# A change to a kernel

A Trainium2 kernel in raw Bass. Each change is traced through the code before it is run; then its result is given, and at the end why.

## The inputs

From the reference program:

~~~python
kernel_name = 'mk_decoder_postln_d1_seqx_r8_cbb2b7'
~~~

The reference program's inputs, by name, type and shape:

~~~text
x: float32 [32, 128, 128]
ctx_1024: float32 [32, 128, 128]
mask_Bx1xSxS2_bk1: bool [32, 1, 128, 128]
L0_attn_w_in: float32 [812, 128]
L0_attn_w_out: float32 [128, 256]
L0_attn_dt_bias: float32 [4]
L0_attn_D: float32 [4]
L0_xattn_Wq: float32 [128, 128]
L0_xattn_bq: float32 [128]
L0_xattn_Wk: float32 [128, 128]
L0_xattn_bk: float32 [128]
L0_xattn_Wv: float32 [128, 128]
L0_xattn_bv: float32 [128]
L0_xattn_Wo: float32 [128, 128]
L0_xattn_bo: float32 [128]
L0_ffn_gate_w: float32 [16, 128]
L0_ffn_gate_bias: float32 [16]
L0_ffn_Wg: float32 [16, 64, 128]
L0_ffn_Wu: float32 [16, 64, 128]
L0_ffn_Wd: float32 [16, 128, 64]
L0_ffn_Ws_g: float32 [128, 128]
L0_ffn_Ws_u: float32 [128, 128]
L0_ffn_Ws_d: float32 [128, 128]
~~~

## The kernel

This version passes the check below. Parts that the changes do not touch are left out, as marked.

~~~python
from contextlib import ExitStack
import concourse.bass as bass
from concourse import mybir
F32 = mybir.dt.float32
F32R = mybir.dt.float32r
BF16 = mybir.dt.bfloat16
U8 = mybir.dt.uint8
ALU = mybir.AluOpType
ACT = mybir.ActivationFunctionType
AX_X = mybir.AxisListType.X
P = 128
NSEQ = 32
GS = 4
NG = NSEQ // GS
GT = GS * P
D_INNER = 256
HEADS = 4
HD = D_INNER // HEADS
ROT = 32
PLAIN = P - ROT
SMALL = 3 * HEADS + ROT
O_Z, O_X, O_B, O_C, O_S = 0, 256, 512, 640, 768
A_FLOOR = 1e-4
LN_EPS = 1e-5
ROUND = 12582912.0
TWO_PI = 6.283185
NEG = -30000.0
# ... lines 28 to 34 stand in the diff
EXPERTS = 16
EI = 64
CHUNKS = EXPERTS * EI // P
NC = CHUNKS + 1
SCALE = 2.5
class Sem:
    def __init__(self, ctx, nc, name, n=1, by=1):
        self.sem = ctx.enter_context(nc.semaphore(name))
        self.n, self.by = n, by
    def prime(self, eng):
        eng.sem_inc(self.sem, 2 * self.n * self.by)
    def at(self, g, k=0):
        return (g * self.n + (2 * self.n + k + 1)) * self.by
class DmaSem:
    def __init__(self, ctx, nc, name, dmas=1):
        self.sem = [ctx.enter_context(nc.semaphore(f"{name}{k}")) for k in range(2)]
        self.step = 16 * dmas
    def prime(self, eng):
        for s in self.sem:
            eng.sem_inc(s, self.step)
    def at(self, g, par):
        return g * (self.step // 2) + self.step * (4 - par) // 2
def pairs(eng, group):
    with eng.Fori(0, NG // 2 - 1) as i:
        group(2 * i, 0, 2)
        group(2 * i + 1, 1, 2)
    group(NG - 2, 0, 1)
    group(NG - 1, 1, 0)
def ahead(eng, group):
    with eng.Fori(0, NG // 2 - 2) as i:
        group(2 * i, 0, 3)
        group(2 * i + 1, 1, 3)
    for left in range(3, -1, -1):
        group(NG - 1 - left, (NG - 1 - left) % 2, left)
def bc(ap, shape):
    return ap.to_broadcast(shape)
def residual_dve(dve, g, bank, other, normed, done, passed, res, stats, mv, times=1.0):
    dve.wait_ge(normed.sem, normed.at(g - 1, 3))
    dve.scalar_tensor_tensor(res[:, :, :], other, times, bank[:, :].rearrange("p (b d) -> p b d", b=GS), ALU.mult, ALU.add)\
        .then_inc(done.sem, 1)
    dve.wait_ge(done.sem, done.at(g, 0))
    for b in range(GS):
# ... lines 77 to 81 left out
def normalise_pool(pool, g, res_ready, done, res, mv, rstd, norm_c, out, out_free=None):
    pool.wait_ge(res_ready.sem, res_ready.at(g, 2 * GS))
    pool.tensor_tensor(rstd[:, :], mv[:, :, 1], norm_c[:, 0, :], ALU.add).then_inc(done.sem, 1)
    pool.tensor_tensor(res[:, :, :], res[:, :, :], bc(mv[:, :, 0:1], [P, GS, P]), ALU.subtract).then_inc(done.sem, 1)
# ... lines 86 to 95 left out
def projection_tensors(ctx, nc, t):
    def sb(name, shape, dt=F32):
        return ctx.enter_context(nc.sbuf_tensor(name, shape, dt))
    def sem(name, n=1):
        return Sem(ctx, nc, name, n)
# ... lines 101 to 103 left out
    a.cin = sb("cin", [P, 2, GT])
    a.c_hl, a.xT_hl = sb("c_hl", [P, 2, GT], F32R), sb("xT_hl", [P, 2, GT], F32R)
    a.part = sb("q_part", [P, 3, GT], BF16), sb("k_part", [P, 3, GT], BF16)
    a.rest = sb("rest", [P, 2, GT])
    a.dram = [nc.dram_tensor(n, (2, rows, P, GT), BF16, kind="Internal").ap() for n, rows in (("q_scratch", NP), ("k_scratch", 3))]
    a.first = sb("q_stack0", [P, XH // 2, GT], BF16), sb("k_stack0", [P, XH // 2, GT], BF16)
    a.ones = ctx.enter_context(nc.semaphore("k_stack0_ones"))
    a.mask8 = sb("mask8", [P, 2, KINDS * GT], U8)
    a.d_mask = DmaSem(ctx, nc, "mask_in")
    a.d_c, a.a_c, a.v_c = DmaSem(ctx, nc, "ctx_in"), sem("ctx_hi"), sem("ctx_lo")
    a.p_x, a.a_x, a.v_x = sem("x1T_mm"), sem("x1T_hi"), sem("x1T_lo")
    a.mm = sem("q_mm"), sem("k_mm")
# ... lines 116 to 119 left out
def context_hi(act, a, g, par):
    act.wait_ge(a.d_c.sem[par], a.d_c.at(g, par))
    act.wait_ge(a.mm[1].sem, a.mm[1].at(g - 1))
    act.activation(a.c_hl[:, 0, :], a.cin[:, par, :], ACT.Copy).then_inc(a.a_c.sem, 1)
def x1T_hi(act, a, g, bank):
    act.wait_ge(a.p_x.sem, a.p_x.at(g))
    act.wait_ge(a.mm[0].sem, a.mm[0].at(g - 1))
    act.activation(a.xT_hl[:, 0, :], bank[:, :], ACT.Copy).then_inc(a.a_x.sem, 1)
def context_lo(dve, a, g, par):
    dve.wait_ge(a.a_c.sem, a.a_c.at(g))
    dve.tensor_tensor(a.c_hl[:, 1, :], a.cin[:, par, :], a.c_hl[:, 0, :].bitcast(F32), ALU.subtract).then_inc(a.v_c.sem, 1)
def x1T_lo(dve, a, g, bank):
    dve.wait_ge(a.a_x.sem, a.a_x.at(g))
    dve.tensor_tensor(a.xT_hl[:, 1, :], bank[:, :], a.xT_hl[:, 0, :].bitcast(F32), ALU.subtract).then_inc(a.v_x.sem, 1)
# ... lines 134 to 137 left out
def part_second(act, a, g, which):
    act.wait_ge(a.dve[which].sem, a.dve[which].at(g))
    act.activation(a.part[which][:, 1, :], a.rest[:, which, :], ACT.Copy).then_inc(a.act[which].sem, 1)
def part_rest(dve, a, g, which, bank):
    dve.wait_ge(a.third[which].sem, a.third[which].at(g - 1))
    dve.wait_ge(a.act[which].sem, a.act[which].at(g, 0))
    dve.scalar_tensor_tensor(a.rest[:, which, :], bank[:, :], a.bqk[:, which:which + 1], a.part[which][:, 0, :],
                             ALU.add, ALU.subtract).then_inc(a.dve[which].sem, 1)
def part_third(pool, a, g, which):
    pool.wait_ge(a.act[which].sem, a.act[which].at(g, 1))
    pool.tensor_tensor(a.part[which][:, 2, :], a.rest[:, which, :], a.part[which][:, 1, :], ALU.subtract)\
# ... lines 149 to 151 left out
        mm = pe.transpose(bank[:, b * P:(b + 1) * P], src[:, b, :], t["ident32"][:, :])
    mm.then_inc(a.p_x.sem, 1)
def project(pe, a, g, which, bank):
    src, ready = ((a.xT_hl, a.v_x), (a.c_hl, a.v_c))[which]
    pe.wait_ge(ready.sem, ready.at(g))
    for n, (w, v) in enumerate(((0, 0), (0, 1), (1, 0))):
        mm = pe.matmul(bank[:, :], a.wqk_hl[:, which, w, :], src[:, v, :], start=(n == 0), stop=(n == 2))
    mm.then_inc(a.mm[which].sem, 1)
def store_parts(sp, a, g, par, which):
# ... lines 161 to 166 left out
    for r, n, p in PAIRS:
        sp.dma_start(a.dram[0][par, r:r + n].rearrange("r p t -> p r t"), bc(a.part[0][:, p, None, :], [P, n, GT]))\
# ... lines 169 to 181 left out
def mixer(nc, t, d, psum, a):
    with ExitStack() as ctx:
        def sb(name, shape, dt=F32):
            return ctx.enter_context(nc.sbuf_tensor(name, shape, dt))
        def sem(name, n=1, by=1):
            return Sem(ctx, nc, name, n, by)
# ... lines 188 to 195 left out
        after = sb("after", [P, P], F32R)
# ... lines 197 to 213 left out
        ang, whole, frac = sb("ang", [P, 2, GT]), sb("whole", [P, 2, GT]), sb("frac", [P, 2, GT])
        trig = sb("trig", [P, 2, GT])
# ... lines 216 to 232 left out
        c_rot = sb("c_rot", [P, 2, 2, 2, GT])
# ... lines 234 to 236 left out
        dve_passed = ctx.enter_context(nc.semaphore("mixer_dve_passed"))
# ... lines 238 to 249 left out
        def split_hi(act, g, par):
            act.wait_ge(s_y.sem, s_y.at(g - 2, 3))
            act.sem_inc(act_passed, 1)
            act.activation(xhl[:, par, 0, :, 1:], xT[:, bass.ds(g * GS, GS), :], ACT.Copy).then_inc(s_hi.sem, 1)
# ... lines 254 to 260 left out
        def fractions(dve, g):
# ... lines 262 to 264 left out
            for k in range(2):
                dve.wait_ge(s_whole.sem, s_whole.at(g, k))
                dve.wait_ge(s_trig.sem, s_trig.at(g - 1, k))
                dve.tensor_tensor(frac[:, k, :], ang[:, k, :], whole[:, k, :], ALU.subtract).then_inc(s_frac.sem, 1)
        def split_lo(dve, g, par):
            dve.wait_ge(s_hi.sem, s_hi.at(g))
            dve.tensor_tensor(xhl[:, par, 1, :, 1:], xT[:, bass.ds(g * GS, GS), :], xhl[:, par, 0, :, 1:].bitcast(F32),
                              ALU.subtract)\
# ... lines 273 to 282 left out
        def features(pe, g, par, cs):
            pe.wait_ge(s_lo.sem, s_lo.at(g))
            freed = [(s_ang, 0), (s_ang, 1), (s_prod, 1), (s_prod, 3), (s_prod, 4), (s_prod, 5)]
            for c in cs:
# ... lines 287 to 290 left out
                for n, (i, v) in enumerate(((0, 0), (0, 1), (1, 0))):
                    mm = pe.matmul(bank[0:m, :], w[:, i, :], xhl[:, par, v, :, 1:], start=(n == 0), stop=(n == 2))
                mm.then_inc(s_feat.sem, 1)
        def coefficients(pool, half):
# ... lines 295 to 302 left out
            pool.tensor_tensor(ngate[:, seqs, :], dt, gamma[:, seqs, :], ALU.subtract).then_inc(s_coef, 1)
            pool.wait_ge(s_coef, n + 5)
            pool.tensor_tensor(lo, dec, hi, ALU.subtract).then_inc(s_coef, 1)
# ... lines 306 to 312 left out
        with ExitStack() as c1:
# ... lines 314 to 336 left out
            def _(sp):
                sp.dma_start(w_in[:, :], d["w_inT"]).then_inc(s_win, 16)
                for g in range(NG):
                    sp.dma_start(xT[:, g * GS:(g + 1) * GS, :], d["xT"][:, g * GT:(g + 1) * GT]
# ... lines 341 to 346 left out
                sp.dma_start(a.cin[:, :, :], d["ctxT"][:, 0:2 * GT].rearrange("p (g t) -> p g t", t=GT)).then_inc(s_att, 16)
                sp.wait_ge(s_att, 9 * 16)
            @block.gpsimd
            def _(pool):
# ... lines 351 to 365 left out
                for k, value in enumerate((LN_EPS, -0.5)):
# ... lines 367 to 396 left out
            def _(act):
# ... lines 398 to 401 left out
                for half, seqs in enumerate(HALVES):
                    for g in range(half * NG // 2, (half + 1) * NG // 2):
                        act.wait_ge(s_mm, g + 1)
                        act.activation(small[:, g * GS:(g + 1) * GS, :], psum[g % 2][:, 0:GS * SMALL], ACT.Copy).then_inc(s_ev, 1)
# ... lines 406 to 416 left out
            def _(dve):
                steps = [0]
                def link(ins):
                    steps[0] += 1
                    ins.then_inc(s_dve, 1)
                    dve.wait_ge(s_dve, steps[0])
# ... lines 423 to 442 left out
                steps[0] += len(parts)
                dve.wait_ge(s_dve, steps[0])
                for w, src in parts:
                    dve.tensor_tensor(w[:, 1], src, w[:, 0].bitcast(F32), ALU.subtract).then_inc(s_dve, 1)
                steps[0] += len(parts)
                dve.wait_ge(s_att, 9 * 16)
                link(dve.tensor_copy(a.wqk_hl[:, :, 0, :], wqk[:, :, :]))
                dve.tensor_tensor(a.wqk_hl[:, :, 1, :], wqk[:, :, :], a.wqk_hl[:, :, 0, :].bitcast(F32), ALU.subtract)
                for half, seqs in enumerate(HALVES):
# ... lines 452 to 454 left out
                    assert steps[0] == BIASED[half], steps
# ... lines 456 to 471 left out
                    assert steps[0] == DONE[half], steps
                fractions(dve, 0)
        xres = sb("xres", [P, 2, GS, P])
        b_rot = sb("b_rot", [P, 2, 2, GT])
        plain = sb("plain", [PLAIN, 2, 2, 2, GT], F32R)
        tz = sb("tz", [P, 2, 2, GT])
# ... lines 478 to 482 left out
        y = sb("y", [P, 2, GT])
# ... lines 484 to 489 left out
        def _(sp):
# ... lines 491 to 493 left out
            for g in range(2):
                sp.dma_start(a.mask8[:, g, :].bitcast(mybir.dt.int32), d["mask"][:, g * GT:(g + 1) * GT])\
# ... lines 496 to 514 left out
        def _(act):
            for s in (a.a_c, a.a_x, *a.act):
                s.prime(act)
            def plain_hi(g, par):
                for k in range(2):
                    act.wait_ge(s_feat.sem, s_feat.at(g, 2 + k))
                    act.wait_ge(s_g.sem, s_g.at(g - 2, GS - 1))
                    act.activation(plain[:, par, k, 0, :], (P0, P1)[k][0:PLAIN, :], ACT.Copy).then_inc(s_hiz.sem, 1)
# ... lines 523 to 594 left out
        def _(dve):
            for s in (s_res, a.v_c, a.v_x, *a.dve):
# ... lines 597 to 607 left out
            def plain_lo(g, par):
                for k in range(2):
                    dve.wait_ge(s_hiz.sem, s_hiz.at(g, k))
                    dve.tensor_tensor(plain[:, par, k, 1, :], (P0, P1)[k][0:PLAIN, :], plain[:, par, k, 0, :].bitcast(F32),
                                      ALU.subtract).then_inc(s_prod.sem, 1)
# ... lines 613 to 679 left out
        def _(pe):
# ... lines 681 to 691 left out
            def tokens(par, b, shift):
                for n, (a, v) in enumerate(((0, 0), (0, 1), (1, 0))):
# ... lines 694 to 696 left out
            def scores(g, par, b):
# ... lines 698 to 700 left out
                for n, (a, v) in enumerate(((0, 0), (0, 1), (1, 0))):
# ... lines 702 to 710 left out
            def skip(g, par):
                for k in range(2):
                    pe.wait_ge(s_yg.sem, s_yg.at(g - 1, k))
                    for n, (a, v) in enumerate(((0, 0), (0, 1), (1, 0))):
# ... lines 715 to 768 left out
def attention(nc, t, d, psum, a, e):
# ... lines 770 to 772 left out
    with ExitStack() as ctx:
        def sb(name, shape, dt=F32):
            return ctx.enter_context(nc.sbuf_tensor(name, shape, dt))
        def sem(name, n=1, by=1):
            return Sem(ctx, nc, name, n, by)
        def raw(name):
            return ctx.enter_context(nc.semaphore(name))
# ... lines 780 to 786 left out
        q_stack, k_stack = ((first, sb(n, [P, XH // 2, GT], BF16)) for first, n in zip(a.first, ("q_stack1", "k_stack1")))
# ... lines 788 to 791 left out
        nmT = sb("nmT", [48, GT], BF16)
# ... lines 793 to 800 left out
        d_m = [DmaSem(ctx, nc, f"max_stacked{h}_", 2) for h in range(2)]
        d_ms = [DmaSem(ctx, nc, f"max_stored{h}_") for h in range(2)]
        m_dram = nc.dram_tensor("max_scratch", (2, 2, 48, 2 * P), BF16, kind="Internal").ap()
        g_mask = sem("mask_ready", GS)
        a_exp, a_mt = sem("prob_ready", 4 * GS), sem("nmT_ready", 2)
        p_x, v_x, (v_q, v_k) = a.p_x, a.v_x, a.dve
# ... lines 807 to 816 left out
        TT0, TT1, SS0, SS1, U0, U1, PF, PO = psum
# ... lines 818 to 822 left out
        def _(sp):
            for s in (d_xs, d_xs):
                s.prime(sp)
            def loads(g, par):
                sp.wait_ge(p_v.sem, p_v.at(g - 2))
                sp.dma_start(cin[:, par, :], d["ctxT"][:, bass.ds(g * GT, GT)]).then_inc(d_c.sem[par], 16)
# ... lines 829 to 831 left out
                sp.dma_start(mask8[:, par, :].bitcast(mybir.dt.int32), d["mask"][:, bass.ds(g * GT, GT)])\
# ... lines 833 to 855 left out
        def _(pool):
# ... lines 857 to 864 left out
                    pool.tensor_copy(mask[:, par, b, :, :].rearrange("p k t -> p (k t)"),
                                     mask8[:, par, b * KINDS * P:(b + 1) * KINDS * P]).then_inc(g_mask.sem, 1)
            def context_lo(g, par):
                pool.wait_ge(a.a_c.sem, a.a_c.at(g))
                pool.tensor_tensor(a.c_hl[:, 1, :], a.cin[:, par, :], a.c_hl[:, 0, :].bitcast(F32), ALU.subtract)\
                    .then_inc(a.v_c.sem, 1)
            def group(g, par, left):
                pool.wait_ge(v_res.sem, v_res.at(g - 1, 0))
                pool.tensor_tensor(xb[:, :, :], x1[:, bass.ds(g * GS, GS), :], bc(b_o[:, None, :], [P, GS, P]), ALU.add)\
                    .then_inc(g_x.sem, 1)
                if left >= 2:
                    masks(g + 2, par, (0,))
                    part_third(pool, a, g + 2, 1)
                    masks(g + 2, par, (1,))
                    part_third(pool, a, g + 2, 0)
                    masks(g + 2, par, (2, 3))
                if left == 3:
                    context_lo(g + 3, 1 - par)
                if left == 2:
                    load_weights(pool, d, e)
                if left == 1:
                    split_weights(pool, e)
                if left:
                    normalise_pool(pool, g, v_res, g_out, res, mv, rstd, norm_c, x2[:, bass.ds(g * GS, GS), :])
            pool.memset(zeros[:, :], 0.0).then_inc(g_init, 1)
            pool.wait_ge(g_init, 1)
            pool.affine_select(out=neg_i[:, :], in_=zeros[:, :], compare_op=ALU.not_equal, fill=MASKED, base=0,
                               pattern=[[1, P]], channel_multiplier=-1).then_inc(g_init, 1)
            masks(0, 0, range(GS))
            pool.memset(k_stack[1][:, :, :].bitcast(F32), TWO_ONES).then_inc(g_init, 1)
            pool.memset(v_d[:, 0], 0.0).then_inc(g_init, 1)
            pool.memset(v_d[:, 1], 0.0).then_inc(g_init, 1)
            pool.memset(ones_d[:, :], 0.0).then_inc(g_init, 1)
            normalise_pool(pool, NG - 1, t["x1_res"], x1_out, res, mv, rstd, norm_c, x1[:, NSEQ - GS:, :])
            pool.wait_ge(g_init, 6)
            pool.memset(ones_d[:, :].rearrange("p (i c) -> p i c", i=UNITS)[:, :, 0:P]
                        .rearrange("p i (c e) -> p i c e", e=4 * XD)[:, :, :, 0:XD], 1.0).then_inc(g_init, 1)
            masks(1, 1, range(GS))
            context_lo(2, 0)
            pool.wait_ge(x1_out.sem, x1_out.at(NG - 1, 3))
            pool.wait_ge(p_s.sem, p_s.at(0, 0))
            prepare_pool(pool, e, prob[:, 0, 0:2, :, :].rearrange("p u i (x y) -> p (u i) x y", x=2))
# ... lines 907 to 913 stand in the diff
                    act.wait_ge(p_t.sem, p_t.at(g, 4 * b + n))
                    act.wait_ge(p_u.sem, p_u.at(g, b - 2))
                    act.activation(prob[:, b % 2, ORDER[n], :, :], (TT0, TT1)[n % 2][:, :], ACT.Exp, scale=XD ** -0.5)\
                        .then_inc(a_exp.sem, 1)
            def store_max(g, par, half):
                act.wait_ge(p_mt.sem, p_mt.at(g, half))
                act.wait_ge(d_ms[half].sem[1 - par], d_ms[half].at(g - 1, 1 - par))
                tok = slice(half * 2 * P, half * 2 * P + 2 * P)
                act.activation(nmT[:, tok], PO[:, :].bitcast(BF16)[0:48, tok], ACT.Copy).then_inc(a_mt.sem, 1)
                act.wait_ge(a_mt.sem, a_mt.at(g, half))
                act.sem_inc(act_passed, 1)
                act.wait_ge(d_m[half].sem[par], d_m[half].at(g - 2, par))
                act.dma_start(m_dram[par, half], nmT[:, tok]).then_inc(d_ms[half].sem[par], 16)
            def stack_max(g, par, half):
                act.wait_ge(d_ms[half].sem[par], d_ms[half].at(g, par))
                tok = slice(half * 2 * P, half * 2 * P + 2 * P)
                for j in range(2):
                    row = 64 * j + NROW
                    act.dma_start(q_stack[par][row:row + 3, :, tok],
                                  m_dram[par, half, 24 * j:24 * j + 24, :].rearrange("(r c) t -> r c t", r=3))\
                        .then_inc(d_m[half].sem[par], 16)
            def group(g, par, left):
                exps(g, 0, 0)
                stack_max(g, par, 1)
                exps(g, 0, 1)
                if left >= 2:
                    x1T_hi(act, a, g + 2, PO)
                    part_first(act, a, g + 2, par, 1, PF)
                if not left:
                    act.wait_ge(e.steps, PREPARED)
                    x2T_hi(act, e, 0, 0)
                exps(g, 1, 0)
                if left >= 2:
                    part_second(act, a, g + 2, 1)
                exps(g, 1, 1)
                if left >= 2:
                    part_first(act, a, g + 2, par, 0, PF)
                if not left:
                    logit_tanh(act, e, 0)
                exps(g, 2, 0)
                if left >= 2:
# ... lines 955 to 972 left out
            act.wait_ge(e.steps, SPREAD)
            ahead(act, group)
        @block.vector
        def _(dve):
            dve.memset(e.open_[:, :, EXPERTS:], SENTINEL)
            for s in (v_v, v_norm, v_max, v_split, v_res, e.v_x, e.v_sc, e.v_grp, e.v_sel):
                s.prime(dve)
            def values(g, par, bank=PF):
# ... lines 981 to 994 left out
            def split_maxima(g, half):
# ... lines 996 to 1002 left out
                dve.tensor_tensor(of(nrest), of(nmax), part(0), ALU.subtract).then_inc(v_split.sem, 1)
# ... lines 1004 to 1006 left out
                dve.tensor_tensor(part(2), of(nrest), part(1), ALU.subtract).then_inc(v_split.sem, 1)
# ... lines 1008 to 1014 left out
            def group(g, par, left):
                if left:
                    maxima(g + 1, 0)
                if left >= 2:
                    x1T_lo(dve, a, g + 2, PO)
                    part_rest(dve, a, g + 2, 1, PF)
# ... lines 1021 to 1023 left out
                if left >= 2:
                    part_rest(dve, a, g + 2, 0, PF)
                if not left:
                    dve.wait_ge(e.steps, PREPARED)
# ... lines 1028 to 1055 left out
            values(0, 0, PF)
# ... lines 1057 to 1064 left out
        def _(pe):
            for s in (p_v, p_s, p_t, p_u, p_mt, p_o, e.p_x, e.p_l, e.p_c, e.p_u, e.p_w):
# ... lines 1067 to 1071 left out
            def x1T(g, par):
                pe.wait_ge(d_xs.sem[par], d_xs.at(g, par))
                pe.wait_ge(a_mt.sem, a_mt.at(g - 2, 1))
                transpose_x1(pe, a, t, xs[:, par], PO)
            def k_proj(g):
                pe.wait_ge(v_v.sem, v_v.at(g - 1, GS - 1))
                project(pe, a, g, 1, PF)
            def q_proj(g):
                pe.wait_ge(v_k.sem, v_k.at(g, 0))
                project(pe, a, g, 0, PF)
            def values(g, par):
                pe.wait_ge(v_q.sem, v_q.at(g, 0))
                project_v(g, par, PF)
# ... lines 1085 to 1108 left out
            def scoresT(g, par, b, p):
                pe.wait_ge(a_exp.sem, a_exp.at(g, 4 * b + 2 * p - 1))
                masked((TT0, TT1), par, b, 0)
                products((TT0, TT1), k_stack, q_stack, NROW + 3, par, b, p, p_t)
            def both(g, par, b, left, p):
                if p == 0:
                    pe.wait_ge(d_m[b // 2].sem[par], d_m[b // 2].at(g, par))
# ... lines 1116 to 1120 left out
            def weigh(g, par, b, k):
                bank = (U0, U1)[b % 2]
                if k == 0:
                    pe.wait_ge(a_exp.sem, a_exp.at(g, 4 * b + 3))
                    pe.wait_ge(v_v.sem, v_v.at(g, b))
                    if b == 0:
                        pe.wait_ge(v_res.sem, v_res.at(g - 1, 0))
                    pe.wait_ge(v_norm.sem, v_norm.at(g, 2 * b - 3))
                src = ones_d[:, :] if k else v_d[:, par, b, :]
                for i in range(4):
                    for u in range(UNITS):
                        mm = pe.matmul(bank[32 * u:32 * u + 32, k * P:(k + 1) * P], src[:, i * P + 32 * u:i * P + 32 * u + 32],
                                       prob[:, b % 2, u, i, :], start=(i == 0), stop=(i == 3), skip_group_check=True)
                if k:
                    mm.then_inc(p_u.sem, 1)
            def max_rows(g, half, freed):
                pe.wait_ge(v_split.sem, v_split.at(g, 4 * half + 3))
                pe.wait_ge(*freed)
                pe.sem_inc(pe_passed, 1)
                for b in range(2 * half, 2 * half + 2):
                    mm = pe.transpose(PO[:, :].bitcast(BF16)[0:48, b * P:(b + 1) * P],
                                      npart[:, b, :, :, :].rearrange("p j r c -> p (j r c)"), ident[:, :])
                mm.then_inc(p_mt.sem, 1)
            def output(g):
                pe.wait_ge(v_norm.sem, v_norm.at(g, 7))
                for b in range(GS):
                    mm = pe.matmul(U0[:, b * P:(b + 1) * P], ctxT[:, b, :], w_o[:, :], start=True, stop=True)
                mm.then_inc(p_o.sem, 1)
            def group(g, par, left):
                both(g, par, 0, left, 0)
                if left >= 2:
                    k_proj(g + 2)
                    x1T(g + 2, par)
                both(g, par, 0, left, 1)
                if not left:
                    pe.wait_ge(e.steps, PREPARED)
                    pe.wait_ge(g_out.sem, g_out.at(0, 3))
                    pe.wait_ge(v_v.sem, v_v.at(g, GS - 1))
                    transpose_x2(pe, e, x2[:, 0:GS, :])
                both(g, par, 1, left, 0)
                weigh(g, par, 0, 0)
                both(g, par, 1, left, 1)
# ... lines 1163 to 1169 stand in the diff
                both(g, par, 2, left, 1)
                if left:
                    max_rows(g + 1, 0, (v_x.sem, v_x.at(g + 2)) if left >= 2 else (a_mt.sem, a_mt.at(g, 1)))
                weigh(g, par, 1, 1)
                both(g, par, 3, left, 0)
                weigh(g, par, 2, 0)
                both(g, par, 3, left, 1)
                weigh(g, par, 2, 1)
                weigh(g, par, 3, 0)
                weigh(g, par, 3, 1)
                if left >= 2:
                    values(g + 2, par)
                if left:
                    max_rows(g + 1, 1, (a_mt.sem, a_mt.at(g + 1, 0)))
                output(g)
                if not left:
                    transpose_weights(pe, e, 0)
            project_v(0, 0, PF)
            project_v(1, 1, U0)
            stacked(0, 0, 0)
            pe.wait_ge(g_init, 2)
            for b in range(2):
                for p in range(2):
                    scores(0, 0, b, p)
            stacked(0, 0, 1)
            for p in range(2):
                scores(0, 0, 2, p)
            max_rows(0, 0, (v_split.sem, v_split.at(0, 3)))
            for p in range(2):
                scores(0, 0, 3, p)
            max_rows(0, 1, (a_mt.sem, a_mt.at(0, 0)))
            pe.wait_ge(g_init, 7)
            pe.wait_ge(v_v.sem, v_v.at(1, GS - 1))
            ahead(pe, group)
class ExpertState:
    pass
def expert_tensors(ctx, nc, t, psum):
    def sb(name, shape, dt=F32):
        return ctx.enter_context(nc.sbuf_tensor(name, shape, dt))
    def sem(name, n=1):
        return Sem(ctx, nc, name, n)
    e = ExpertState()
    e.PF, e.ident32 = psum[6], t["ident32"]
    e.w_raw = sb("w_raw", [P, 2, NC, P])
# ... lines 1214 to 1220 stand in the diff
    e.xT_hl = [sb("xT_hl_c0", [P, 2, GT], F32R)]
    e.cwT = [sb(f"cwT{k}", [P, GT], F32R) for k in range(2)]
    e.th16 = sb("th16", [P, GS, EXPERTS])
    e.score, e.biased = sb("score", [P, GS, EXPERTS]), sb("biased", [P, GS, EXPERTS])
    e.hi2, e.lo2, e.sum2 = (sb(n, [P, GS * 4, 2]) for n in ("hi2", "lo2", "sum2"))
    e.cross, e.gsum = sb("cross", [P, GS * 4]), sb("gsum", [P, GS, 4])
    e.above, e.tie = sb("above", [P, GS, 4, 4]), sb("tie", [P, GS, 4, 4])
    e.rank, e.penalty = sb("rank", [P, GS, 4]), sb("penalty", [P, GS, 4])
    e.open_ = sb("open_", [P, GS, EXPERTS + 4])
    e.top = sb("top", [P, GS, 8])
    e.marked = sb("marked", [P, GS, EXPERTS + 4])
    e.chosen, e.wsum = sb("chosen", [P, GS, EXPERTS]), sb("wsum", [P, GS])
    e.cw, e.cw_hl = sb("cw", [P, GS, EXPERTS]), sb("cw_hl", [P, GS, 2, EXPERTS], F32R)
    e.loaded, e.steps, e.dve_passed = (ctx.enter_context(nc.semaphore(n)) for n in
# ... lines 1235 to 1241 stand in the diff
    before, steps = e.before, e.steps
    pool.memset(pick[:, :, :, :], 1.0).then_inc(steps, 1)
    pool.memset(before[:, :, :], 1.0).then_inc(steps, 1)
    pool.wait_ge(steps, 2)
    pool.affine_select(out=pick[:, :, :, :], in_=pick[:, :, :, :], compare_op=ALU.is_equal, fill=0.0, base=0,
                       pattern=[[-2, CHUNKS], [-1, 2], [0, EI]], channel_multiplier=1).then_inc(steps, 1)
    pool.affine_select(out=before[:, :, :], in_=before[:, :, :], compare_op=ALU.is_gt, fill=0.0, base=0,
                       pattern=[[1, 4], [-1, 4]], channel_multiplier=0).then_inc(steps, 1)
    pool.wait_ge(steps, 4)
    pool.affine_select(out=pick[:, :, :, :], in_=pick[:, :, :, :], compare_op=ALU.not_equal, fill=1.0, base=-EXPERTS,
                       pattern=[[-2, CHUNKS], [-1, 2], [0, EI]], channel_multiplier=1).then_inc(steps, 1)
    pool.wait_ge(steps, 5)
    pool.tensor_copy(e.spread[:, :, :], pick[:, :, :, :].rearrange("p c e i -> p c (e i)")).then_inc(steps, 1)
    for cwT in e.cwT:
        pool.memset(cwT[:, :].bitcast(F32), 0.0).then_inc(steps, 1)
def load_weights(pool, d, e):
    for k, (name, shared) in enumerate((("WgT", "Ws_gT"), ("WuT", "Ws_uT"))):
        pool.dma_start(e.w_raw[:, k, 0, :], d[shared]).then_inc(e.loaded, 16)
        pool.dma_start(e.w_raw[:, k, 1:, :], d[name].rearrange("p (c n) -> p c n", n=P)).then_inc(e.loaded, 16)
    pool.dma_start(e.w_down[:, 0, :], d["Ws_dT"]).then_inc(e.loaded, 16)
    pool.dma_start(e.w_down[:, 1:, :], d["WdT"].rearrange("(c p) n -> p c n", p=P)).then_inc(e.loaded, 16)
# ... lines 1263 to 1281 stand in the diff
    act.activation(e.th16[:, :, :], e.PF[:, 0:GS * EXPERTS], ACT.Tanh, scale=0.5).then_inc(e.a_l.sem, 1)
def copy_weights(act, e, g, par):
    act.wait_ge(e.p_c.sem, e.p_c.at(g))
    act.wait_ge(e.p_w.sem, e.p_w.at(g - 2, CHUNKS - 1))
    act.activation(e.cwT[par][0:32, :], e.PF[0:32, :], ACT.Copy).then_inc(e.a_c.sem, 1)
def x2T_lo(dve, e, g, par):
    dve.wait_ge(e.a_x.sem, e.a_x.at(g))
    dve.tensor_tensor(e.xT_hl[par][:, 1, :], e.PF[:, :], e.xT_hl[par][:, 0, :].bitcast(F32), ALU.subtract).then_inc(e.v_x.sem, 1)
def expert_scores(dve, e, g):
    dve.wait_ge(e.a_l.sem, e.a_l.at(g))
    dve.wait_ge(e.v_sel.sem, e.v_sel.at(g - 1, 11))
    dve.tensor_scalar(e.score[:, :, :], e.th16[:, :, :], 0.5, 0.5, ALU.mult, ALU.add).then_inc(e.v_sc.sem, 1)
    dve.wait_ge(e.v_sc.sem, e.v_sc.at(g, 0))
    dve.wait_ge(e.v_grp.sem, e.v_grp.at(g - 1, 1))
    dve.tensor_tensor(e.biased[:, :, :], e.score[:, :, :], bc(e.bias[:, None, :], [P, GS, EXPERTS]), ALU.add)\
        .then_inc(e.v_sc.sem, 1)
def rank_groups(dve, e, g):
    def step(k, ins):
        ins.then_inc(e.v_grp.sem, 1)
        dve.wait_ge(e.v_grp.sem, e.v_grp.at(g, k))
    dve.wait_ge(e.v_sc.sem, e.v_sc.at(g, 1))
    four = e.biased[:, :, :].rearrange("p b (q n e) -> p (b q) n e", q=4, n=2)
    step(0, dve.tensor_tensor(e.hi2[:, :, :], four[:, :, :, 0], four[:, :, :, 1], ALU.max))
    step(1, dve.tensor_tensor(e.lo2[:, :, :], four[:, :, :, 0], four[:, :, :, 1], ALU.min))
    step(2, dve.tensor_tensor(e.sum2[:, :, :], e.hi2[:, :, :], e.lo2[:, :, :], ALU.add))
    step(3, dve.tensor_tensor(e.cross[:, :], e.hi2[:, :, 0], e.hi2[:, :, 1], ALU.add))
    gs = e.gsum[:, :, :].rearrange("p b q -> p (b q)")
    step(4, dve.tensor_tensor(gs, e.sum2[:, :, 0], e.sum2[:, :, 1], ALU.max))
    step(5, dve.tensor_tensor(gs, gs, e.cross[:, :], ALU.max))
    mine, other = bc(e.gsum[:, :, :, None], [P, GS, 4, 4]), bc(e.gsum[:, :, None, :], [P, GS, 4, 4])
    step(6, dve.tensor_tensor(e.above[:, :, :, :], other, mine, ALU.is_gt))
    step(7, dve.tensor_tensor(e.tie[:, :, :, :], other, mine, ALU.is_ge))
    step(8, dve.tensor_tensor(e.tie[:, :, :, :], e.tie[:, :, :, :], bc(e.before[:, None, :, :], [P, GS, 4, 4]), ALU.mult))
    step(9, dve.tensor_tensor(e.above[:, :, :, :], e.above[:, :, :, :], e.tie[:, :, :, :], ALU.max))
    step(10, dve.tensor_tensor(e.tie[:, :, :, 0:2], e.above[:, :, :, 0:2], e.above[:, :, :, 2:4], ALU.add))
    step(11, dve.tensor_tensor(e.rank[:, :, :], e.tie[:, :, :, 0], e.tie[:, :, :, 1], ALU.add))
    dve.wait_ge(e.v_sel.sem, e.v_sel.at(g - 1, 0))
    step(12, dve.tensor_scalar(e.penalty[:, :, :], e.rank[:, :, :], 2.0, -1.0e30, ALU.is_ge, ALU.mult))
def select_experts(dve, e, g):
    def step(k, ins):
        ins.then_inc(e.v_sel.sem, 1)
        dve.wait_ge(e.v_sel.sem, e.v_sel.at(g, k))
    dve.wait_ge(e.v_grp.sem, e.v_grp.at(g, 12))
    step(0, dve.tensor_tensor(e.open_[:, :, 0:EXPERTS].rearrange("p b (q e) -> p b q e", q=4),
                              e.biased[:, :, :].rearrange("p b (q e) -> p b q e", q=4),
                              bc(e.penalty[:, :, :, None], [P, GS, 4, 4]), ALU.add))
    dve.sem_inc(e.dve_passed, 1)
    for b in range(GS):
        dve.max(e.top[:, b, :], e.open_[:, b, 0:EXPERTS]).then_inc(e.v_sel.sem, 1)
    dve.wait_ge(e.v_sel.sem, e.v_sel.at(g, 4))
    step(5, dve.memset(e.top[:, :, 4:], SENTINEL))
    dve.sem_inc(e.dve_passed, 1)
    for b in range(GS):
        dve.match_replace(e.marked[:, b, :], e.top[:, b, :], e.open_[:, b, :], TAKEN).then_inc(e.v_sel.sem, 1)
    dve.wait_ge(e.v_sel.sem, e.v_sel.at(g, 9))
def share_weights(dve, e, g):
    def step(k, ins):
        ins.then_inc(e.v_sel.sem, 1)
        dve.wait_ge(e.v_sel.sem, e.v_sel.at(g, k))
    step(10, dve.tensor_scalar(e.chosen[:, :, :], e.marked[:, :, 0:EXPERTS], TAKEN, None, ALU.is_ge))
    step(11, dve.tensor_tensor(e.chosen[:, :, :], e.chosen[:, :, :], e.score[:, :, :], ALU.mult))
    step(12, dve.tensor_reduce(e.wsum[:, :], e.chosen[:, :, :], AX_X, ALU.add))
    step(13, dve.tensor_scalar(e.wsum[:, :], e.wsum[:, :], 1e-20, None, ALU.add))
    step(14, dve.reciprocal(e.wsum[:, :], e.wsum[:, :]))
    step(15, dve.scalar_tensor_tensor(e.cw[:, :, :], e.chosen[:, :, :], SCALE, bc(e.wsum[:, :, None], [P, GS, EXPERTS]),
                                      ALU.mult, ALU.mult))
    dve.wait_ge(e.p_c.sem, e.p_c.at(g - 1))
    step(16, dve.tensor_copy(e.cw_hl[:, :, 0, :], e.cw[:, :, :]))
    step(17, dve.tensor_tensor(e.cw_hl[:, :, 1, :], e.cw[:, :, :], e.cw_hl[:, :, 0, :].bitcast(F32), ALU.subtract))
def transpose_x2(pe, e, src):
# ... lines 1352 to 1363 stand in the diff
    pe.wait_ge(e.a_l.sem, e.a_l.at(g))
    for b in range(GS):
        mm = pe.transpose(e.PF[0:32, b * P:(b + 1) * P],
                          e.cw_hl[:, b, :, :].rearrange("p v e -> p (v e)").bitcast(F32), e.ident32[:, :])
    mm.then_inc(e.p_c.sem, 1)
def experts(nc, t, d, out, psum, e):
    with ExitStack() as ctx:
        def sb(name, shape, dt=F32):
            return ctx.enter_context(nc.sbuf_tensor(name, shape, dt))
        def sem(name, n=1, by=1):
            return Sem(ctx, nc, name, n, by)
        def raw(name):
            return ctx.enter_context(nc.semaphore(name))
        w_up, w_down, spread, xT_hl, cwT = e.w_up, e.w_down, e.spread, e.xT_hl, e.cwT
        xT_hl.append(sb("xT_hl_c1", [P, 2, GT], F32R))
        xs = sb("xs_c", [P, 2, GS, P])
        sg = sb("sg", [P, 2, GT])
        gu = sb("gu", [P, 2, GT])
        hid = sb("hid", [P, NC, GT])
        res, stats, mv, rstd = t["res"], t["stats"], t["mv"], t["rstd"]
        normed = sb("normed", [P, 2, GS, P])
        x2, ident32, norm_c = t["x2"], t["ident32"], t["norm_c"]
        d_x, d_out = DmaSem(ctx, nc, "x2_staged"), DmaSem(ctx, nc, "out_stored")
        p_x, p_u, p_w, a_c = e.p_x, e.p_u, e.p_w, e.a_c
        p_g, p_d, a_s = sem("gate_mm", NC), sem("down_mm", NC), sem("silu_ready", NC)
        v_gu, v_hid = sem("gu_ready", NC), sem("hid_ready", CHUNKS)
        v_res, g_out, x2_out = sem("res_c_ready", 1 + 2 * GS), sem("out_ready", 4), t["x2_out"]
        dve_passed = e.dve_passed
        GG, UU, WW, PF, PO = psum[0:2], psum[2:4], psum[4:6], psum[6], psum[7]
        block = ctx.enter_context(nc.Block())
        @block.sync
        def _(sp):
            d_x.prime(sp)
            sp.sem_inc(d_x.sem[0], 16)
            d_out.prime(sp)
            def load(g, par):
                sp.wait_ge(p_x.sem, p_x.at(g - 2))
                sp.dma_start(xs[:, par, :, :], x2[:, bass.ds(g * GS, GS), :]).then_inc(d_x.sem[par], 16)
            def group(g, par, left):
                if left == 2:
                    load(g + 2, par)
                sp.wait_ge(g_out.sem, g_out.at(g, 3))
# ... lines 1406 to 1421 left out
        def _(act):
# ... lines 1423 to 1428 left out
            def group(g, par, left):
                nxt = (g + 1, 1 - par)
                for c in range(2, NC):
                    silu(g, par, c)
                    if left and c == 2:
                        x2T_hi(act, e, *nxt)
                    if left and c == 3:
                        logit_tanh(act, e, g + 1)
                if left:
                    silu(*nxt, 0)
                    copy_weights(act, e, *nxt)
                    silu(*nxt, 1)
# ... lines 1441 to 1444 left out
        def _(dve):
# ... lines 1446 to 1460 left out
            def group(g, par, left):
                nxt = (g + 1, 1 - par)
                for c in range(2, NC):
                    hidden(g, par, c)
                    if left and c == 2:
                        x2T_lo(dve, e, *nxt)
# ... lines 1467 to 1473 left out
                if left:
                    hidden(*nxt, 0)
                    hidden(*nxt, 1)
                dve.wait_ge(p_d.sem, p_d.at(g, NC - 1))
                residual_dve(dve, g, PO, x2[:, bass.ds(g * GS, GS), :], g_out, v_res, dve_passed, res, stats, mv, times=2.0)
            hidden(0, 0, 0)
            hidden(0, 0, 1)
            dve.wait_ge(x2_out.sem, x2_out.at(NG - 1, 3))
            pairs(dve, group)
        @block.tensor
        def _(pe):
            for s in (p_g, p_d):
                s.prime(pe)
            def x2T(g, par):
                pe.wait_ge(d_x.sem[par], d_x.at(g, par))
                pe.wait_ge(a_c.sem, a_c.at(g - 1))
                transpose_x2(pe, e, xs[:, par])
            def up(g, par, c):
                k = (par + c) % 2
                for which, bank, freed, done in ((0, GG[k], a_s, p_g), (1, UU[k], v_gu, p_u)):
                    pe.wait_ge(freed.sem, freed.at(g, c - 2))
                    for n, (a, v) in enumerate(((0, 0), (0, 1), (1, 0))):
                        mm = pe.matmul(bank[:, :], w_up[:, which, a, c, :], xT_hl[par][:, v, :], start=(n == 0), stop=(n == 2))
                    mm.then_inc(done.sem, 1)
                if c:
                    pe.wait_ge(a_c.sem, a_c.at(g))
                    pe.wait_ge(v_hid.sem, v_hid.at(g, c - 3))
                    pe.matmul(WW[(c - 1) % 2][:, :], spread[:, c - 1, :], cwT[par][:, :], start=True, stop=True)\
                        .then_inc(p_w.sem, 1)
            def down(g, c):
                if c == 0:
                    pe.wait_ge(v_gu.sem, v_gu.at(g, 0))
                    pe.wait_ge(v_res.sem, v_res.at(g - 1, 0))
                else:
                    pe.wait_ge(v_hid.sem, v_hid.at(g, c - 1))
                for b in range(GS):
                    mm = pe.matmul(PO[:, b * P:(b + 1) * P], hid[:, c, b * P:(b + 1) * P], w_down[:, c, :],
                                   start=(c == 0 and b == 0), stop=(c == NC - 1), skip_group_check=True)
                mm.then_inc(p_d.sem, 1)
            def group(g, par, left):
                nxt = (g + 1, 1 - par)
                for c in range(2, NC):
                    up(g, par, c)
                    down(g, c - 2)
# ... lines 1518 to 1524 stand in the diff
                down(g, NC - 2)
                if left:
                    up(*nxt, 1)
                down(g, NC - 1)
            up(0, 0, 0)
            up(0, 0, 1)
            pairs(pe, group)
def build(nc, d, out):
    with ExitStack() as ctx:
        psum = [ctx.enter_context(nc.psum_tensor(f"bank{k}", [P, 512], F32)) for k in range(8)]
        t = {k: ctx.enter_context(nc.sbuf_tensor(k, [P, NSEQ, P], F32)) for k in ("x1", "x2")}
        t["ident"] = ctx.enter_context(nc.sbuf_tensor("ident", [P, P], BF16))
        t["ident32"] = ctx.enter_context(nc.sbuf_tensor("ident32", [P, P], F32))
        for name in ("w_v", "w_o", "b_v", "b_o"):
            t[name] = ctx.enter_context(nc.sbuf_tensor(name, [P, P], F32))
        a = projection_tensors(ctx, nc, t)
        for name, shape in (("res", [P, GS, P]), ("stats", [P, GS, 6]), ("mv", [P, GS, 2]), ("rstd", [P, GS])):
            t[name] = ctx.enter_context(nc.sbuf_tensor(name, shape, F32))
        for x in ("x1", "x2"):
            t[x + "_res"], t[x + "_out"] = Sem(ctx, nc, x + "_sum_ready", 1 + 2 * GS), Sem(ctx, nc, x + "_ready", 4)
        t["norm_c"] = ctx.enter_context(nc.sbuf_tensor("norm_c", [P, 2, GS], F32))
        mixer(nc, t, d, psum, a)
        e = expert_tensors(ctx, nc, t, psum)
        attention(nc, t, d, psum, a, e)
        experts(nc, t, d, out, psum, e)
_DRAM = {
    "x": "x", "xT": "x", "ctxT": "ctx_1024", "mask": "mask_Bx1xSxS2_bk1", "w_inT": "L0_attn_w_in", "w_outT": "L0_attn_w_out",
    "dt_bias": "L0_attn_dt_bias", "D": "L0_attn_D", "Wq": "L0_xattn_Wq", "bq": "L0_xattn_bq", "Wk": "L0_xattn_Wk",
    "bk": "L0_xattn_bk", "Wv": "L0_xattn_Wv", "bv": "L0_xattn_bv", "Wo": "L0_xattn_Wo", "bo": "L0_xattn_bo",
    "gate_wT": "L0_ffn_gate_w", "gate_bias": "L0_ffn_gate_bias", "WgT": "L0_ffn_Wg", "WuT": "L0_ffn_Wu", "WdT": "L0_ffn_Wd",
    "Ws_gT": "L0_ffn_Ws_g", "Ws_uT": "L0_ffn_Ws_u", "Ws_dT": "L0_ffn_Ws_d",
}
def lay_out(inputs):
    import numpy as np
    a = {k: np.asarray(inputs[v]) for k, v in _DRAM.items()}
    a["x"] = a["x"].reshape(-1, P)
    a["xT"] = a["xT"].reshape(-1, P).T
    a["ctxT"] = a["ctxT"].reshape(-1, P).T
    m = np.asarray(a["mask"]).reshape(NSEQ, P, P)
    kinds = (m, np.roll(m, P // 2, 1), m.swapaxes(1, 2), np.roll(m.swapaxes(1, 2), P // 2, 1))
    a["mask"] = np.ascontiguousarray(np.stack(kinds).transpose(2, 1, 0, 3)).reshape(P, NSEQ * KINDS * P).view(np.int32)
# ... lines 1566 to 1569 left out
    a["WgT"] = a["WgT"].reshape(EXPERTS * EI, P).T
    a["WuT"] = a["WuT"].reshape(EXPERTS * EI, P).T
    a["WdT"] = a["WdT"].transpose(0, 2, 1).reshape(EXPERTS * EI, P)
# ... lines 1573 to 1583 left out
~~~

## The check

Each version is built for the chip and then run in the instruction-level simulator with its race detector on. The run must end, and the outputs must be finite and agree with the reference within bounds. A version can fail by a data race, a semaphore race, a deadlock, NaN or inf, wrong values, a read of memory that it has not written, or a refusal by the build. The simulator fills memory that was never written with NaN and refuses most reads of bytes that still belong to an earlier tile.

## Change 1, to the kernel above

~~~diff
--- before.py
+++ after.py
@@ -28,7 +28,7 @@
 XH = 16
 XD = P // XH
 SENTINEL, TAKEN = -3.0e38, 3.0e38
-SPREAD, PREPARED = 6, 14
+SPREAD, PREPARED = 6, 12
 TWO_ONES = 1 + 0x3F80 / 2**23
 MASKED = -1.0e15
 KINDS = 4
@@ -907,7 +907,7 @@
             ahead(pool, group)
         @block.scalar
         def _(act):
-            for s in (a_exp, a_mt, *d_m, *d_ms, e.a_x, e.a_l, e.a_c):
+            for s in (a_exp, a_mt, *d_m, *d_ms, e.a_x, e.a_l, e.a_c, e.a_f):
                 s.prime(act)
             def exps(g, b, p):
                 for n in (2 * p, 2 * p + 1):
@@ -1163,7 +1163,7 @@
                 if left >= 2:
                     q_proj(g + 2)
                 if not left:
-                    expert_logits(pe, e, 0, 0)
+                    expert_logits(pe, e, 0)
                 weigh(g, par, 0, 1)
                 both(g, par, 2, left, 0)
                 weigh(g, par, 1, 0)
@@ -1214,7 +1214,7 @@
     e.w_up = sb("w_up", [P, 2, 2, NC, P], F32R)
     e.w_down = sb("w_down", [P, NC, P])
     e.wg_raw = sb("wg_raw", [P, EXPERTS])
-    e.w_gate = sb("w_gate", [P, 2, EXPERTS], F32R)
+    e.xT32 = sb("xT32", [P, GT])
     e.bias = sb("bias", [P, EXPERTS])
     e.spread = sb("spread", [P, CHUNKS, P], F32R)
     e.before = sb("before", [P, 4, 4])
@@ -1235,7 +1235,7 @@
                                        ("expert_weights", "expert_pool_steps", "expert_dve_passed"))
     e.p_x, e.p_l, e.p_c = sem("x2T_mm"), sem("logit_mm"), sem("cwT_mm")
     e.p_u, e.p_w = sem("up_mm", NC), sem("weight_mm", CHUNKS)
-    e.a_x, e.a_l, e.a_c = sem("x2T_hi"), sem("logit_tanh"), sem("cwT_ready")
+    e.a_x, e.a_l, e.a_c, e.a_f = sem("x2T_hi"), sem("logit_tanh"), sem("cwT_ready"), sem("x2T_f32")
     e.v_x, e.v_sc, e.v_grp, e.v_sel = sem("x2T_lo"), sem("scores_ready", 2), sem("groups_ranked", 13), sem("select_dve", 18)
     return e
 def prepare_pool(pool, e, pick):
@@ -1263,19 +1263,19 @@
     pool.dma_start(e.wg_raw[:, :], d["gate_wT"]).then_inc(e.loaded, 16)
     pool.dma_start(e.bias[:, :], d["gate_bias"].partition_broadcast(P)).then_inc(e.loaded, 16)
 def split_weights(pool, e):
-    w_raw, w_up, wg_raw, w_gate, steps = e.w_raw, e.w_up, e.wg_raw, e.w_gate, e.steps
+    w_raw, w_up, steps = e.w_raw, e.w_up, e.steps
     pool.wait_ge(e.loaded, 8 * 16)
     for k in range(2):
         pool.tensor_copy(w_up[:, k, 0], w_raw[:, k]).then_inc(steps, 1)
-    pool.tensor_copy(w_gate[:, 0, :], wg_raw[:, :]).then_inc(steps, 1)
-    pool.wait_ge(steps, 11)
+    pool.wait_ge(steps, 10)
     for k in range(2):
         pool.tensor_tensor(w_up[:, k, 1], w_raw[:, k], w_up[:, k, 0].bitcast(F32), ALU.subtract).then_inc(steps, 1)
-    pool.tensor_tensor(w_gate[:, 1, :], wg_raw[:, :], w_gate[:, 0, :].bitcast(F32), ALU.subtract).then_inc(steps, 1)
 def x2T_hi(act, e, g, par):
     act.wait_ge(e.p_x.sem, e.p_x.at(g))
     act.wait_ge(e.p_u.sem, e.p_u.at(g - 2, NC - 1))
     act.activation(e.xT_hl[par][:, 0, :], e.PF[:, :], ACT.Copy).then_inc(e.a_x.sem, 1)
+    act.wait_ge(e.p_l.sem, e.p_l.at(g - 1))
+    act.activation(e.xT32[:, :], e.PF[:, :], ACT.Copy).then_inc(e.a_f.sem, 1)
 def logit_tanh(act, e, g):
     act.wait_ge(e.p_l.sem, e.p_l.at(g))
     act.wait_ge(e.v_sc.sem, e.v_sc.at(g - 1, 0))
@@ -1352,12 +1352,11 @@
     for b in range(GS):
         mm = pe.transpose(e.PF[:, b * P:(b + 1) * P], src[:, b, :], e.ident32[:, :])
     mm.then_inc(e.p_x.sem, 1)
-def expert_logits(pe, e, g, par):
+def expert_logits(pe, e, g):
     pe.wait_ge(e.v_x.sem, e.v_x.at(g))
+    pe.wait_ge(e.a_f.sem, e.a_f.at(g))
     for b in range(GS):
-        for n, (a, v) in enumerate(((0, 0), (0, 1), (1, 0))):
-            mm = pe.matmul(e.PF[:, b * EXPERTS:(b + 1) * EXPERTS], e.xT_hl[par][:, a, b * P:(b + 1) * P], e.w_gate[:, v, :],
-                           start=(n == 0), stop=(n == 2))
+        mm = pe.matmul(e.PF[:, b * EXPERTS:(b + 1) * EXPERTS], e.xT32[:, b * P:(b + 1) * P], e.wg_raw[:, :], start=True, stop=True)
     mm.then_inc(e.p_l.sem, 1)
 def transpose_weights(pe, e, g):
     pe.wait_ge(e.v_sel.sem, e.v_sel.at(g, 17))
@@ -1518,7 +1517,7 @@
                     if left and c == 2:
                         x2T(*nxt)
                     if left and c == 3:
-                        expert_logits(pe, e, *nxt)
+                        expert_logits(pe, e, g + 1)
                 if left:
                     up(*nxt, 0)
                     transpose_weights(pe, e, g + 1)
~~~

### Trace

1. The hunks, in order.
   - `PREPARED` goes from 14 to 12.
   - ACT's prime list in attention gains `e.a_f`.
   - The attention call to `expert_logits` drops `par`.
   - `w_gate` ([P,2,16] F32R, 128 bytes per partition) goes, and `xT32` ([P,512] F32, 2048 bytes) arrives.
   - A semaphore `a_f` ("x2T_f32", n=1) is added.
   - `split_weights` loses two Pool instructions and waits for 10 instead of 11.
   - `x2T_hi` gains a wait on `p_l.at(g - 1)` and a second ACT read of PF into `xT32`.
   - `expert_logits` becomes one fp32 matmul per block, reading `xT32` and `wg_raw`, with an added wait on `a_f`.
   - The call in experts passes `g + 1`.

2. The step count. `prepare_pool` increments `steps` for two memsets (2), two affine_selects (4), a third (5), the tensor_copy (6) and two `cwT` memsets (8). `split_weights` adds two copies (10), so `pool.wait_ge(steps, 10)` is reachable and requires both copies. Two subtractions make 12, equal to `PREPARED`. `SPREAD` = 6 is unaffected. A wait for 12 therefore means every Pool step has completed.

3. Who writes `wg_raw` before PE reads it? `pool.dma_start(e.wg_raw[:, :], d["gate_wT"]).then_inc(e.loaded, 16)` is one of eight DMAs: four raw up and gate weights, two down weights, `wg_raw` and bias. Pool waits for `8 * 16`, the full sum, so all have landed. The later Pool increments depend on that wait. PE performs `pe.wait_ge(e.steps, PREPARED)` in the last attention group before `transpose_x2`, and `expert_logits(pe, e, 0)` follows it. The load is ordered before the read, and no printed line writes `wg_raw` again.

4. Semaphore values for `a_f`. Priming adds 2·1·1 = 2. `at(0)` is 3, `at(1)` is 4 and `at(7)` is 10. The instruction increments once per x2T_hi: g=0 in attention, g=1..7 in experts. The wait for 3 needs the first real activation. Only ACT increments it, in order, so no foreign increment can meet the wait.

5. The new wait `act.wait_ge(e.p_l.sem, e.p_l.at(g - 1))`. At g=0 it asks for 2, and PE primes `e.p_l` by 2. At g=1 it asks for 3, given by the logits of group 0 in attention. At g=7 it asks for 9, given by group 6. Could it block a cycle? `logit_tanh` for g-1 already waited for the same value earlier on ACT, so the wait is already satisfied. It also closes the overwrite of `xT32` while the earlier logits read it. No deadlock arises here.

6. Matmul operands. The stationary operand is `xT32[:, b*128:(b+1)*128]`, [128 features, 128 tokens]. The moving one is `wg_raw` [128,16]. The output is [128,16] in PF columns b·16, 64 columns in all. Both are F32, as are the operands of the `w_down` matmul. K is 128, and nothing accumulates across instructions, so `start=True, stop=True` for each b loses no sum although they share a bank. The product matches the former split one at fp32 precision. `logit_tanh` still reads 64 columns.

7. PF overwritten while someone reads it? `expert_logits` waits on `v_x.at(g)`, which closes DVE's read of PF, and on `a_f.at(g)`, which closes ACT's second read. The first ACT read is closed through `a_x` then `v_x`. PE versus both readers is ordered. The removed read of `xT_hl` by the logits leaves the `up` matmuls, which follow on PE after the `v_x` wait, so their data is still covered.

8. Now the two readers against each other. ACT issues:
   - `act.activation(e.xT_hl[par][:, 0, :], e.PF[:, :], ACT.Copy).then_inc(e.a_x.sem, 1)`
   - the satisfied wait on `p_l`
   - `act.activation(e.xT32[:, :], e.PF[:, :], ACT.Copy).then_inc(e.a_f.sem, 1)`

   DVE issues `dve.wait_ge(e.a_x.sem, e.a_x.at(g))` and then a tensor_tensor with `e.PF[:, :]` as input. For g=0, `a_x` reaches 3 when the first activation completes. That frees DVE to read all 128 partitions and 512 columns of bank 6. ACT's next instruction reads exactly the same bank and partitions. Does anything order them? DVE does not wait on `a_f`, and ACT does not wait on `v_x` before the second activation. No ordering line exists in either direction.

9. Does read against read matter? The Trainium skill's PSUM page says that two different engines on one bank × quadrant at once raise PSUM_COLLISION, ScalarE read with VectorE read included, and that the colliding readers mostly get wrong data. Before the change ACT read PF once and DVE read it only after that read had completed, so the pair was serial. At 512 elements each read lasts hundreds of nanoseconds; DVE's becomes eligible at the `a_x` increment, and ACT's second follows its first with its wait on `p_l` already satisfied. For g=1..7 in experts the same pair recurs, with `x2T_hi` and `x2T_lo` after their c == 2 work.

10. Does this code otherwise keep engines apart by bank? `max_rows(g + 1, 1, (a_mt.sem, a_mt.at(g + 1, 0)))` makes PE wait for ACT's read of the other half of PO, although the columns are disjoint. The printed `part_first` and `part_rest` are joined by `a.act[which].at(g, 0)`. The bank is treated as the unit there, and the new pair breaks from it.

11. Remaining places. `copy_weights` and the `cwT` transposes come after `a_l`, later than both reads. SBUF grows by 2048 − 128 = 1920 bytes per partition during attention and experts; many allocations are left out, so the total cannot be formed. The DVE lines around `x2T_lo` in attention and experts are partly left out; a wait on `a_f` there is excluded, because the name is new and the diff shows no such line.

12. Weighing. Counts, priming, data arrival, matmul shapes and WAR on `xT32` all hold. The one fault is the unordered ACT and DVE access to PSUM bank 6, first possible at group 0 of the experts' preparation. It is a bank conflict if the checker treats two reads of one bank as one. Values would otherwise be right, so the expected first failure is the bank conflict, with a pass as the main alternative.

Verdict before the run: it fails with a data race (chance of passing: 37 in 100).

### Result

The version failed with a data race.

~~~text
PsumBankConflict: PSUM bank conflict (core 0): DVE READ(bank6) and the earlier Activation READ(bank6) both use PSUM bank 6, partitions 0-31, and nothing orders them: the earlier instruction is Activation instruction #352 and engine DVE is only synchronized with Activation instructions through #351.
Prior Instruction I-3729 : ACT Activation wait:S[logit_mm]>=2 out=[dt.float32@xT32_set:[[512, 128], [1, 512]]] in=[dt.float32@bank6_set:[[512, 128], [1, 512]], 0, 1, 0] func=ActivationFunctionType.Copy  update:S[x2T_f32]++1
Current Instruction I-4617 : DVE TensorTensor wait:S[x2T_hi]>=3 out=[dt.float32r@xT_hl_c0_set+512:[[1024, 128], [1, 512]]] in=[dt.float32@bank6_set:[[512, 128], [1, 512]], dt.float32@xT_hl_c0_set:[[1024, 128], [1, 512]]] op=AluOpType.subtract  update:S[x2T_lo]++1
~~~

## Trying a fix

Step 8 found it: Activation #352 is the `xT32` copy (its wait `logit_mm` >= 2), unordered with DVE's bank 6 read after `x2T_hi` >= 3, known only through #351. Both ACT reads must precede the `a_x` increment; reordering them in `x2T_hi` mends every group without another wait.

~~~diff
--- before.py
+++ after.py
@@ -1273,8 +1273,8 @@
 def x2T_hi(act, e, g, par):
     act.wait_ge(e.p_x.sem, e.p_x.at(g))
+    act.wait_ge(e.p_l.sem, e.p_l.at(g - 1))
+    act.activation(e.xT32[:, :], e.PF[:, :], ACT.Copy).then_inc(e.a_f.sem, 1)
     act.wait_ge(e.p_u.sem, e.p_u.at(g - 2, NC - 1))
     act.activation(e.xT_hl[par][:, 0, :], e.PF[:, :], ACT.Copy).then_inc(e.a_x.sem, 1)
-    act.wait_ge(e.p_l.sem, e.p_l.at(g - 1))
-    act.activation(e.xT32[:, :], e.PF[:, :], ACT.Copy).then_inc(e.a_f.sem, 1)
 def logit_tanh(act, e, g):
     act.wait_ge(e.p_l.sem, e.p_l.at(g))
~~~

ACT completes in order, so `a_x` at 3 now covers both reads of bank 6, and DVE starts after them. PE still waits for `v_x` and `a_f` before the logits overwrite the bank. No wait, count or allocation is added, so a new deadlock is unlikely. The remaining risk is a fault that the conflict hid, in the fp32 logits or in left-out lines. Chance of passing: 90 in 100.

The patched version passed the check.

The run confirms that the reordering removes the reported conflict and that no fault hid behind it in the simulator; the patched version was not run on a chip. The patch cures the fault: both reads of `e.PF` now precede the increment that releases DVE. The cause's "must precede the `a_x` increment" is too strong: a wait on `v_x` before the second read would also order the pair.

## Why change 1 failed

The deciding rule is in the message and in the Trainium skill's PSUM page: accesses by two engines to one bank and quadrant must be ordered, reads against reads included. Before the change DVE's wait on `a_x` was enough, because the activation that raised it was ACT's last read of `e.PF` before DVE's.

A chip would be harmed if the reads overlap: the page measured ScalarE-read with VectorE-read raising PSUM_COLLISION, mostly with wrong data. This kernel on a chip: not run.

The trace in hindsight. Steps 8 and 9 decided it, and they hold. The pass of the patched version bears out the counts in steps 2 to 5 as well: priming 2, `at(0)` 3, `at(7)` 10, `steps` 8, 10, 12 and eight DMAs. Its build also shows that the SBUF total, which step 11 could not form, fits. Step 10 calls `part_first` printed, but only its calls are: its body is left out, so only the wait in `part_rest` can be read there. The verdict does not rest on it.

Step 12's "group 0 of the experts' preparation" is right: that group runs in the attention block, as step 4 says. Step 5's order for `logit_tanh` in experts is borne out by the printed ACT `group`; step 11 excluded an unseen DVE wait by the new name. The first result settles the doubt in step 12 whether two reads of one bank count.

To carry over. When a change adds an access to a PSUM bank after the increment that releases another engine to the same bank and quadrant, check that a wait orders the two accesses, in either direction, even if both only read.
